# A change to a kernel

A Trainium2 kernel in raw Bass. Each change is traced through the code before it is run; then its result is given, and at the end why.

## The inputs

From the reference program:

~~~python
kernel_name = 'mk_vit_tower_d2_tok_img256_r4_19ad4b'
~~~

The reference program's inputs, by name, type and shape:

~~~text
x: float32 [2, 64, 64, 64]
L0_tok_conv1_w: float32 [16, 64]
L0_tok_conv1_b: float32 [16]
L0_tok_bn_gamma: float32 [16]
L0_tok_bn_beta: float32 [16]
L0_tok_bn_mean: float32 [16]
L0_tok_bn_var: float32 [16]
L0_tok_conv2_w: float32 [9, 16]
L0_tok_conv2_b: float32 [9]
L0_attn_Wq: float32 [64, 64]
L0_attn_bq: float32 [64]
L0_attn_Wk: float32 [64, 64]
L0_attn_bk: float32 [64]
L0_attn_Wv: float32 [64, 64]
L0_attn_bv: float32 [64]
L0_attn_beta: float32 [2]
L0_ffn_Wr: float32 [64, 8]
L0_ffn_W1s: float32 [64, 256]
L0_ffn_b1s: float32 [256]
L0_ffn_W2s: float32 [256, 64]
L0_ffn_b2s: float32 [64]
L0_ffn_W1p: float32 [8, 64, 256]
L0_ffn_b1p: float32 [8, 256]
L0_ffn_W2p: float32 [8, 256, 64]
L0_ffn_b2p: float32 [8, 64]
L1_attn_Wqkv: float32 [64, 192]
L1_attn_bqkv: float32 [192]
L1_ffn_ln1_w: float32 [64]
L1_ffn_ln2_w: float32 [64]
L1_ffn_wq: float32 [64, 64]
L1_ffn_wk: float32 [32, 64]
L1_ffn_wv: float32 [32, 64]
L1_ffn_wo: float32 [64, 64]
L1_ffn_router_w: float32 [8, 64]
L1_ffn_w1: float32 [8, 170, 64]
L1_ffn_w2: float32 [8, 64, 170]
L1_ffn_w3: float32 [8, 170, 64]
~~~

## The kernel

This version passes the check below. Parts that the changes do not touch are left out, as marked.

~~~python
from contextlib import ExitStack
import numpy as np
import concourse.bass as bass
from concourse import mybir
ALU = mybir.AluOpType
ACT = mybir.ActivationFunctionType
F32 = mybir.dt.float32
BF16 = mybir.dt.bfloat16
AX = mybir.AxisListType
P = 128
B = 2
C = 64
S = 64
N = C * S
NT = N // P
T = B * NT
QB = 512
NQ = N // QB
SUB = QB // P
CR = 16
TAPS = 9
NE = 8
F0 = 256
F1 = 170
NH, NKV, HD = 4, 2, 16
ALPHA = float(np.float32(0.99))
NEG = -1e30
def stage_semaphores(nc, ctx, prefix):
# ... lines 29 to 33 left out
    def sem(name):
        taken.append(nc.alloc_semaphore(prefix + name))
        return taken[-1]
    return sem
def involution_stage(nc, t, H):
    POOL_T = 10
    DVE_T = NT - POOL_T
    CH = B * N // QB
    with ExitStack() as ctx:
        sb = lambda n, s, d=F32: ctx.enter_context(nc.sbuf_tensor(n, s, d))
        ps = lambda n, s, d=F32: ctx.enter_context(nc.psum_tensor(n, s, d))
        sem = stage_semaphores(nc, ctx, "")
        rows = [sb(f"x_rows{i}", [P, B, NT, S + 2]) for i in range(3)]
# ... lines 47 to 59 left out
        rows_in = [sem("rows_in0"), sem("rows_in1")]
# ... lines 61 to 66 left out
        half = CH // 2
        with nc.Block() as block:
            @block.sync
            def _(sp):
# ... lines 71 to 95 left out
            def _(pe):
# ... lines 97 to 113 left out
            def _(act):
# ... lines 115 to 150 left out
            def _(pool):
# ... lines 152 to 154 left out
            def _(dve):
# ... lines 156 to 168 left out
def norm_stage(nc, name, H, XT, ident, centred, eps, gain=None, U=None, paired=False):
    turns = U is None
# ... lines 171 to 173 left out
    with ExitStack() as ctx:
        sb = lambda n, s, d=F32: ctx.enter_context(nc.sbuf_tensor(name + n, s, d))
        sem = stage_semaphores(nc, ctx, name)
# ... lines 177 to 183 left out
        def rows(x, g):
# ... lines 185 to 189 left out
        with nc.Block() as block:
            @block.vector
            def _(dve):
# ... lines 193 to 221 left out
            def _(act):
# ... lines 223 to 243 left out
            def _(pe):
# ... lines 245 to 255 left out
MAX_ROW = 32
BIAS_ROWS = MAX_ROW + 3
QUERY_PARTS, KEY_PARTS = (0, 0, 1, 0, 2, 1), (0, 1, 0, 2, 0, 1)
def attention0_steps():
    steps = [("k", c) for c in range(N // 1024)] + [("q", 0)]
# ... lines 261 to 289 left out
    last = B * NQ - 1
# ... lines 291 to 295 left out
def attention0_stage(nc, t, H, XT, identb):
    steps = attention0_steps()
    blocks = B * NQ
    PROBS = 4
    setup = [s for s in steps if s[0] in "kqv"]
    with ExitStack() as ctx:
        sb = lambda n, s, d=F32: ctx.enter_context(nc.sbuf_tensor("at0_" + n, s, d))
        ps = lambda n, s, d=F32: ctx.enter_context(nc.psum_tensor("at0_" + n, s, d))
        sem = stage_semaphores(nc, ctx, "at0_")
        QT, QH, QL = sb("QT", [P, B, N]), sb("QH", [P, B, N], BF16), sb("QL", [P, B, N], BF16)
        KT, KH, KL = sb("KT", [P, B, N // 2]), sb("KH", [P, B, N // 2], BF16), sb("KL", [P, B, N // 2], BF16)
# ... lines 307 to 311 left out
        fin_rhs, ones = sb("ident_twice", [P, C]), sb("ones", [P, 1])
# ... lines 313 to 315 left out
        mx = sb("mx", [P, 2, SUB, N // 1024, 2])
        nm = sb("nm", [P, 3, SUB])
        nm_p = sb("nm_parts", [P, SUB, C + MAX_ROW + 4], BF16)
        sums = sb("sums", [P, QB])
        total = sb("total", [P, 2, 2, QB])
        rec, scaled = sb("rec", [P, SUB]), sb("scaled", [P, SUB, C])
        exp_ps = [ps(f"exp_ps{i}", [P, 2, QB]) for i in range(2)]
        max_ps = ps("max_ps", [P, 2, QB])
        o_ps = ps("o_ps", [P, QB])
        fin_ps = ps("fin_ps", [P, QB])
# ... lines 326 to 330 left out
        max_mm, max_read, nm_step, nm_ready = sem("max_mm"), sem("max_read"), sem("nm_step"), sem("nm_ready")
        nm_turned, nm_rows = sem("nm_turned"), sem("nm_rows")
        exp_mm, exp_done, pv_mm, total_step = sem("exp_mm"), sem("exp_done"), sem("pv_mm"), sem("total_step")
        o_copied, fin_mm, fin_read, fin_step = sem("o_copied"), sem("fin_mm"), sem("fin_read"), sem("fin_step")
        scratch = [nc.dram_tensor(f"at0_bias_part{i}", (P, P), BF16, kind="Internal").ap() for i in range(3)]
        turned = fin_ps[0:C + BIAS_ROWS, :].bitcast(BF16)
        fin = fin_ps[:, 0:SUB * (C + 1)].rearrange("p (s c) -> p s c", s=SUB)
        loads_w = 8
        half = lambda a, rows=C: slice(a * C, a * C + rows)
        with nc.Block() as block:
            @block.sync
            def _(sp):
# ... lines 343 to 361 left out
            def _(pe):
                pe.wait_ge(w_in, 16 * (loads_w - 1))
                n_setup = n_max = n_exp = n_pv = 0
                def setup_bank_free():
                    if n_setup >= 2:
                        kind, c = setup[n_setup - 2]
                        pe.wait_ge({"k": kh_ready, "q": qt_ready, "v": v_ready}[kind], c + 1)
                for step in steps:
                    if step[0] in "kqv":
                        c = step[1]
                        bank = exp_ps[n_setup % 2]
# ... lines 373 to 393 left out
                    elif step[0] == "max":
                        _, g, i = step
# ... lines 396 to 428 left out
                    elif step[0] == "exp":
                        _, g, u = step
# ... lines 431 to 446 left out
                    elif step[0] == "pv":
                        _, g, u = step
                        pe.wait_ge(exp_done, n_pv + 1)
                        if u == 0 and g:
                            pe.wait_ge(o_copied, g)
# ... lines 452 to 454 left out
                        mm.then_inc(pv_mm, 1)
                        n_pv += 1
                    elif step[0] == "fin":
                        g = step[1]
                        pe.wait_ge(o_copied, g + 1)
                        pe.wait_ge(total_step, UNITS * (g + 1))
                        pe.wait_ge(nm_rows, 2 * min(g + 2, blocks))
# ... lines 462 to 467 left out
                        mm.then_inc(fin_mm, 1)
            @block.scalar
            def _(act):
                act.wait_ge(w_in, 16 * (loads_w - 1))
                n_setup = n_exp = 0
                for step in steps:
                    if step[0] == "k":
                        c = step[1]
                        act.wait_ge(k_mm, c + 1)
                        bank = exp_ps[n_setup % 2]
                        cols = slice(c * QB, (c + 1) * QB)
                        act.activation(KT[:, :, cols], bank[:, :, :], ACT.Identity, bias=bias[:, 1:2]).then_inc(kt_ready, 1)
                        act.activation(KH[:, :, cols], bank[:, :, :], ACT.Identity, bias=bias[:, 1:2]).then_inc(kh_ready, 1)
                    elif step[0] == "q":
                        c = step[1]
                        act.wait_ge(qt_ready, c + 1)
                        cols = slice(c * QB, (c + 1) * QB)
                        act.activation(QH[:, :, cols], QT[:, :, cols], ACT.Copy).then_inc(qh_ready, 1)
                    elif step[0] == "exp":
                        n = n_exp
                        act.wait_ge(exp_mm, n + 1)
                        if n >= PROBS:
                            block_no, unit = divmod(n - PROBS, UNITS)
                            act.wait_ge(pv_mm, n - PROBS + 1)
                            act.wait_ge(total_step, block_no * UNITS + max(unit, 1))
                        act.activation(probs[:, n % PROBS, :, :], exp_ps[n % 2][:, :, :], ACT.Exp).then_inc(exp_done, 1)
                        n_exp += 1
                    elif step[0] == "out":
                        g = step[1]
                        act.wait_ge(pv_mm, UNITS * (g + 1))
                        if g:
                            act.wait_ge(fin_mm, g)
                        act.activation(sums[:, :], o_ps[:, :], ACT.Copy).then_inc(o_copied, 1)
# ... lines 501 to 503 left out
            def _(pool):
                pool.memset(QB_rows[:, :], 0.0).then_inc(rows_zero, 1)
                pool.memset(nm_p[:, :, :], 0.0).then_inc(nm_zero, 1)
                pool.memset(ones[:, :], 1.0).then_inc(nm_zero, 1)
                n_exp = 0
                for step in steps:
                    if step[0] == "q":
                        c = step[1]
                        pool.wait_ge(qh_ready, c + 1)
                        cols = slice(c * QB, (c + 1) * QB)
                        pool.tensor_tensor(QL[:, :, cols], QT[:, :, cols], QH[:, :, cols],
                                           ALU.subtract).then_inc(ql_ready, 1)
                    elif step[0] == "exp":
                        _, g, u = step
# ... lines 518 to 522 left out
                        pool.wait_ge(exp_done, n + 1)
                        if u == 1:
                            if g >= 2:
                                pool.wait_ge(fin_mm, g - 1)
# ... lines 527 to 537 left out
            def _(dve):
# ... lines 539 to 549 left out
                for step in steps:
                    if step[0] == "k":
                        c = step[1]
                        cols = slice(c * QB, (c + 1) * QB)
                        dve.wait_ge(kt_ready, c + 1)
                        dve.wait_ge(kh_ready, c + 1)
                        dve.tensor_tensor(KL[:, :, cols], KT[:, :, cols], KH[:, :, cols], ALU.subtract).then_inc(kl_ready, 1)
# ... lines 557 to 568 left out
                    elif step[0] == "max":
                        _, g, i = step
# ... lines 571 to 573 left out
                        dve.tensor_reduce(mx[:, g % 2, s, cp, :], max_ps[:, :, :], AX.X, ALU.max).then_inc(max_read, 1)
                    elif step[0] == "close":
                        g = step[1]
                        if g:
                            dve.wait_ge(nm_turned, g)
                        dve.wait_ge(max_read, MAX_STEPS * (g + 1))
# ... lines 580 to 591 left out
                    elif step[0] == "turn":
                        g = step[1]
                        j = g % NQ
                        dve.wait_ge(nm_turned, g + 1)
                        for a in range(2):
                            rows = slice(a * C + MAX_ROW, a * C + MAX_ROW + 3)
                            dve.tensor_copy(QB_rows[rows, j * QB:(j + 1) * QB], turned[rows, 0:QB]).then_inc(nm_rows, 1)
                    elif step[0] == "fin":
                        g = step[1]
                        tile = g * SUB
                        dve.wait_ge(fin_mm, g + 1)
                        dve.reciprocal(rec[:, :], fin[:, :, C]).then_inc(fin_step, 1)
                        dve.wait_ge(fin_step, 2 * g + 1)
                        dve.tensor_tensor(scaled[:, :, :], fin[:, :, 0:C],
                                          rec[:, :].unsqueeze(2).broadcast_to([P, SUB, C]), ALU.mult).then_inc(fin_read, 1)
                        dve.wait_ge(fin_read, g + 1)
                        dve.tensor_tensor(H[:, tile:tile + SUB, :], H[:, tile:tile + SUB, :], scaled[:, :, :],
                                          ALU.add).then_inc(fin_step, 1)
                    if step[0] in "kqv":
                        n_setup += 1
# ... lines 612 to 621 stand in the diff
        for h in range(NH):
            for s in range(SUB):
# ... lines 624 to 678 stand in the diff
        elif step == "proj":
# ... lines 680 to 686 stand in the diff
                 for n in TURN_SEQUENCE}
    with ExitStack() as ctx:
        sb = lambda n, s, d=F32: ctx.enter_context(nc.sbuf_tensor("at1_" + n, s, d))
        ps = lambda n, s, d=F32: ctx.enter_context(nc.psum_tensor("at1_" + n, s, d))
        sem = stage_semaphores(nc, ctx, "at1_")
        QT, KT = sb("QT", [P, B, NQ, NH, QB], BF16), sb("KT", [P, B, NKV, N], BF16)
        V = sb("V", [P, B, NT, NKV, 32])
        w = sb("wqkv", [2 * C, P])
        wo = sb("wo", [P, NH * (C + 1)])
        mask = sb("mask", [P, 2, P], BF16)
        cos, sin = sb("cos", [P, NT, HD // 2]), sb("sin", [P, NT, HD // 2])
        qk = sb("qk", [P, QK_BUFS, SUB, NH + NKV, HD])
        turn_v, turn_g = sb("turn_v", [P, 2, SUB, NH + NKV, HD // 2]), sb("turn_g", [P, 2, SUB, NH + NKV, HD // 2])
        QA, KA = sb("QA", [P, 2, SUB, NH, 6, HD], BF16), sb("KA", [P, 2, SUB, NKV, 6, HD], BF16)
        probs = sb("probs", [P, PROBS, 2, QB])
        mx = sb("mx", [P, 2, R, NQ])
        nm = sb("nm", [P, M_PARTS, R])
        nm_p = sb("nm_parts", [P, M_PARTS, R], BF16)
        nm_t = sb("nm_turned", [M_PARTS * R, P], BF16)
        sums = sb("sums", [P, QB])
# ... lines 707 to 726 stand in the diff
            im, n = TURN_SEQUENCE[i]
            r = qk[:, i % QK_BUFS, :, :, :]
            lo, hi = r[:, :, :, 0:HD // 2], r[:, :, :, HD // 2:HD]
            table = lambda x: x[:, n * SUB:(n + 1) * SUB, :].unsqueeze(2).broadcast_to([P, SUB, NH + NKV, HD // 2])
            lo_sin, hi_sin = tmp[:, 0, :, :, :], tmp[:, 1, :, :, :]
            qa, ka = QA[:, i % 2, :, :, :, :], KA[:, i % 2, :, :, :, :]
            q, k = r[:, :, 0:NH, :], r[:, :, NH:NH + NKV, :]
            eng.wait_ge(slot_done, proj_slot[i] + 1)
            eng.tensor_tensor(lo_sin, lo, table(sin), ALU.mult).then_inc(step_sem, 1)
            eng.tensor_tensor(hi_sin, hi, table(sin), ALU.mult).then_inc(step_sem, 1)
            eng.wait_ge(step_sem, own + 2)
            eng.tensor_tensor(lo, lo, table(cos), ALU.mult).then_inc(step_sem, 1)
            eng.tensor_tensor(hi, hi, table(cos), ALU.mult).then_inc(step_sem, 1)
            eng.wait_ge(step_sem, own + 4)
            eng.tensor_tensor(lo, lo, hi_sin, ALU.subtract).then_inc(step_sem, 1)
            eng.tensor_tensor(hi, hi, lo_sin, ALU.add).then_inc(step_sem, 1)
            eng.wait_ge(step_sem, own + 6)
            if i >= 2:
                eng.wait_ge(slot_mm, turn_slot[i - 2] + 2)
            for s in (0, 1, 2):
                eng.tensor_copy(qa[:, :, :, s, :], q).then_inc(step_sem, 1)
            for s in (0, 3, 5):
                eng.tensor_copy(ka[:, :, :, s, :], k).then_inc(step_sem, 1)
            eng.wait_ge(step_sem, own + 12)
            eng.tensor_tensor(q, q, qa[:, :, :, 0, :], ALU.subtract).then_inc(step_sem, 1)
            eng.tensor_tensor(k, k, ka[:, :, :, 0, :], ALU.subtract).then_inc(step_sem, 1)
            eng.wait_ge(step_sem, own + 14)
            for s in (3, 4):
                eng.tensor_copy(qa[:, :, :, s, :], q).then_inc(step_sem, 1)
            for s in (1, 4):
                eng.tensor_copy(ka[:, :, :, s, :], k).then_inc(step_sem, 1)
            eng.wait_ge(step_sem, own + 18)
            eng.tensor_tensor(q, q, qa[:, :, :, 3, :], ALU.subtract).then_inc(step_sem, 1)
            eng.tensor_tensor(k, k, ka[:, :, :, 1, :], ALU.subtract).then_inc(step_sem, 1)
            eng.wait_ge(step_sem, own + 20)
            eng.tensor_copy(qa[:, :, :, 5, :], q).then_inc(step_sem, 1)
            eng.tensor_copy(ka[:, :, :, 2, :], k).then_inc(step_sem, 1)
            eng.wait_ge(step_sem, own + 22)
            return own + 22
        def wait_roped(eng, i):
            if i < ROPE_ON_VECTOR:
                eng.wait_ge(roped_v, i + 1)
            else:
                eng.wait_ge(roped_g, i - ROPE_ON_VECTOR + 1)
        with nc.Block() as block:
            @block.sync
# ... lines 773 to 778 stand in the diff
                        row = QT[ROWS + p:ROWS + p + 1, im, q, :, :].rearrange("p h (s t) -> p (h s) t", s=SUB)
                        sp.dma_start(row, nm_t[p * R:(p + 1) * R, :]).then_inc(rows_in, 16)
                sp.wait_ge(rows_in, 16 * M_PARTS * blocks)
# ... lines 782 to 796 stand in the diff
                        slot_free()
                        for k in range(SUB):
                            mm = pe.matmul(exp_ps[slot % 2][:, 0, k * P:(k + 1) * P],
                                           XT[half(im), (m * SUB + k) * P:(m * SUB + k + 1) * P], w[half(im), :],
                                           start=True, stop=True)
                        mm.then_inc(slot_mm, 1)
                        slot += 1
                    elif step == "turn":
                        wait_roped(pe, n)
                        for src, count in ((QA, NH), (KA, NKV)):
                            slot_free()
                            for h in range(count):
                                for k in range(SUB):
                                    mm = pe.transpose(bits(exp_ps[slot % 2])[:, (h * SUB + k) * P:(h * SUB + k + 1) * P],
                                                      src[:, n % 2, k, h, :, :].rearrange("p s d -> p (s d)"), identb[:, :])
                            mm.then_inc(slot_mm, 1)
                            slot += 1
                    elif step == "max":
                        im, q = BLOCK_ORDER[n]
# ... lines 816 to 824 stand in the diff
                            mm = pe.matmul(bank[:, keys - P:keys], identb[:, :], mask[:, 0, :], start=False, stop=True)
                        mm.then_inc(max_mm, 1)
# ... lines 827 to 842 stand in the diff
                            mm = pe.matmul(bank[:, c0:QB], KT[0:ROWS + M_PARTS, im, g, k * P:(k + 1) * P],
                                           QT[0:ROWS + M_PARTS, im, q, 2 * g + a, c0:QB],
                                           start=True, stop=k < SUB * q)
                            if k >= SUB * q:
                                mm = pe.matmul(bank[:, c0:c0 + P], identb[:, :], mask[:, 1, :], start=False, stop=True)
                        mm.then_inc(slot_mm, 1)
                        slot += 1
                    elif step == "pv":
                        im, q = BLOCK_ORDER[n]
                        c0 = max(0, i - SUB * q) * P
                        pe.wait_ge(slot_done, unit_slot[n, 2 * i + 1] + 1)
                        if i == 0 and n:
                            pe.wait_ge(o_copied, n)
                        for h in range(NH):
                            unit = first_unit[n] + 2 * i + h // 2
                            mm = pe.matmul(o_ps[32 * h:32 * h + 32, c0:QB], V[:, im, i, h // 2, :],
                                           probs[:, unit % PROBS, h % 2, c0:QB], start=(i == 0),
                                           stop=(i == SUB * (q + 1) - 1))
# ... lines 861 to 870 stand in the diff
                act.wait_ge(filled, 2)
                for step, n, i in steps:
                    if step == "proj":
                        im, m = TURN_SEQUENCE[n]
                        act.wait_ge(slot_mm, slot + 1)
                        if n >= QK_BUFS:
                            wait_roped(act, n - QK_BUFS)
                        src = exp_ps[slot % 2][:, 0, :].rearrange("p (t h d) -> p t h d", t=SUB, d=HD)
                        act.activation(qk[:, n % QK_BUFS, :, :, :], src[:, :, 0:NH + NKV, :], ACT.Copy)
                        act.activation(V[:, im, m * SUB:(m + 1) * SUB, :, 0:HD], src[:, :, NH + NKV:, :],
                                       ACT.Copy).then_inc(slot_done, 1)
                        slot += 1
                    elif step == "turn":
                        im, m = TURN_SEQUENCE[n]
                        rows = QT[0:ROWS, im, m, :, :], KT[0:ROWS, im, :, m * QB:(m + 1) * QB]
                        for dst, count in zip(rows, (NH, NKV)):
                            act.wait_ge(slot_mm, slot + 1)
                            act.activation(dst, bits(exp_ps[slot % 2])[:, 0:count * QB]
                                           .rearrange("p (h q) -> p h q", h=count), ACT.Copy).then_inc(slot_done, 1)
                            slot += 1
                    elif step == "exp":
                        im, q = BLOCK_ORDER[n]
                        c0 = max(0, i // NKV - SUB * q) * P
                        act.wait_ge(slot_mm, slot + 1)
                        if units >= PROBS:
                            act.wait_ge(pv_mm, (units - PROBS) // 2 + 1)
                        act.activation(probs[:, units % PROBS, :, c0:QB], exp_ps[slot % 2][:, :, c0:QB], ACT.Exp,
                                       scale=HD ** -0.5).then_inc(slot_done, 1)
                        slot += 1
                        units += 1
                    elif step == "out":
# ... lines 902 to 914 stand in the diff
                pool.wait_ge(filled, 1)
                pool.memset(V[:, :, :, :, HD:HD + 1], 1.0).then_inc(filled, 1)
                pool.wait_ge(w_in, 16 * len(loads))
                own = 0
                for step, n, i in steps:
                    if step == "rope" and n >= ROPE_ON_VECTOR:
                        own = rope(pool, rope_g, own, turn_g, n)
                        pool.sem_inc(roped_g, 1)
                    elif step == "fin" and i == SUB - 1:
                        im, q = BLOCK_ORDER[n]
                        x = heads[:, :, :, 0:C]
                        u = U[:, im * NT + q * SUB:im * NT + (q + 1) * SUB, :]
                        pool.wait_ge(rec_ready, n + 1)
                        pool.tensor_tensor(x, x, rec[:, :, :].unsqueeze(3).broadcast_to([P, SUB, NH, C]),
                                           ALU.mult).then_inc(head_step, 1)
                        pool.wait_ge(head_step, HEAD_STEPS * n + 1)
                        pool.tensor_tensor(x[:, :, 0:2, :], x[:, :, 0:2, :], x[:, :, 2:4, :], ALU.add).then_inc(head_step, 1)
                        pool.wait_ge(head_step, HEAD_STEPS * n + 2)
                        pool.tensor_tensor(x[:, :, 0, :], x[:, :, 0, :], x[:, :, 1, :], ALU.add).then_inc(head_step, 1)
                        pool.wait_ge(head_step, HEAD_STEPS * n + 3)
                        pool.tensor_tensor(u, u, x[:, :, 0, :], ALU.add).then_inc(head_step, 1)
                pool.wait_ge(head_step, HEAD_STEPS * blocks)
            @block.vector
            def _(dve):
                dve.wait_ge(w_in, 16 * len(loads))
                own = chain = maxes = 0
                def nm_done(ins):
                    nonlocal chain
                    ins.then_inc(nm_step, 1)
                    chain += 1
                    dve.wait_ge(nm_step, chain)
                for step, n, i in steps:
                    if step == "rope" and n < ROPE_ON_VECTOR:
                        own = rope(dve, rope_v, own, turn_v, n)
                        dve.sem_inc(roped_v, 1)
# ... lines 950 to 976 stand in the diff
GATE_PARTS, BIAS_PARTS = (0, 0, 0, 1, 1, 2), (0, 1, 2, 0, 1, 0)
def moe_steps(per_block, shared):
    blocks = N // QB
    total = blocks * per_block
    steps = [("logits", 0, 0)]
    for b in range(total + 7):
        if b < total:
            steps.append(("up", b, 0))
        nb, k = divmod(b - 2 - shared, per_block)
# ... lines 986 to 998 left out
        if k == per_block - 1 and 0 <= nb < blocks:
            steps.append(("fin", nb, 0))
    return steps
def moe_stage(nc, name, t, H, XT, ident, identb, size, shared, gated, denom_eps, residual=None, out=None):
    E = NE + shared
    NB = N // QB
    HT = -(-E * size // P)
    PER = HT if gated else HT // 2
    TPU = 1 if gated else 2
# ... lines 1008 to 1013 stand in the diff
        sb = lambda n, s, d=F32: ctx.enter_context(nc.sbuf_tensor(name + n, s, d))
        ps = lambda n, s, d=F32: ctx.enter_context(nc.psum_tensor(name + n, s, d))
        sem = stage_semaphores(nc, ctx, name)
        wr = sb("router", [2 * C, NE])
        w1 = sb("w1", [2 * C, PER, 2, P])
        w2 = sb("w2", [P, HT, C])
        pick = sb("pick", [2 * C, PER - shared, P], BF16)
        b1 = None if gated else sb("b1", [P, HT])
# ... lines 1022 to 1028 left out
        gate_t = sb("gate_t", [2 * C, N], BF16)
        logits = sb("logits", [P, T, NE])
        g = {n: sb("g_" + n, [P, T, NE]) for n in ("p", "eq", "oh", "p2")}
        col = sb("cols", [P, 4, T])
# ... lines 1033 to 1036 left out
        gate_ps = ps("gate_ps", [P, B, QB])
        o_ps = ps("o_ps", [P, QB])
        fin_ps = ps("fin_ps", [P, QB])
        rank_in, w_in, logits_mm, logits_in = sem("rank_in"), sem("w_in"), sem("logits_mm"), sem("logits_in")
        gate_step, exp_ready, cols_zero = sem("gate_step"), sem("exp_ready"), sem("cols_zero")
        cols_ready, turned, gate_in = sem("cols_ready"), sem("turned"), sem("gate_in")
# ... lines 1043 to 1045 left out
        o_copied, fin_mm, fin_read, mixed = sem("o_copied"), sem("fin_mm"), sem("fin_read"), sem("mixed")
        out_written = sem("out_written")
        half = lambda a, rows=C: slice(a * C, a * C + rows)
        loads = [(w1[half(a), :, :, :], "w1") for a in range(2)] + [(pick[half(a), :, :], "pick") for a in range(2)]
        loads += [(w2[:, :, :], "w2")] + ([] if gated else [(b1[:, :], "b1"), (b2[:, 0, :], "b2")])
        fin = fin_ps[:, :].rearrange("p (s b c) -> p s b c", s=SUB, b=B)
# ... lines 1052 to 1056 left out
        with nc.Block() as block:
            @block.sync
            def _(sp):
                for a in range(2):
                    sp.dma_start(wr[half(a), :], t[name + "router"]).then_inc(rank_in, 16)
                sp.dma_start(rank[:, :], t["rank"].broadcast_to([P, NE])).then_inc(rank_in, 16)
# ... lines 1063 to 1079 left out
            def _(pe):
                fins = turns = 0
                for step, n, i in steps:
                    nb, k = divmod(n, PER)
                    cols = slice(nb * QB, (nb + 1) * QB)
                    if step == "logits":
                        pe.wait_ge(rank_in, 16 * 3)
                        for j in range(NT):
                            for a in range(B):
                                bank = first_ps[a] if j < SUB else later_ps[a]
# ... lines 1090 to 1103 left out
                    elif step == "turn":
# ... lines 1105 to 1107 left out
                        if fins:
                            pe.wait_ge(fin_read, fins)
                        for s in range(SUB):
                            j = n * SUB + s
                            mm = pe.transpose(turned_ps[:, s * P:(s + 1) * P],
                                              gate_cols[:, B * j:B * (j + 1), :].rearrange("p b r -> p (b r)"), identb[:, :])
                        mm.then_inc(turned, 1)
                        turns += 1
                    elif step == "gate":
                        m = gates_to(n)
                        pe.wait_ge(gate_in, nb + 1)
                        if m > 1:
                            pe.wait_ge(weighted, m - 1)
# ... lines 1121 to 1127 stand in the diff
                        if k == 0 and nb:
                            pe.wait_ge(o_copied, nb)
                        if k == 0 and not gated:
                            pe.wait_ge(gate_in, nb + 1)
                            pe.wait_ge(b2_in, 16 * 2 * len(BIAS_PARTS))
                            for a in range(B):
                                pe.matmul(o_ps[half(a), :], b2_rows[half(a, GR), :], gate_t[half(a, GR), cols],
                                          start=True, stop=False)
                        if k < shared:
# ... lines 1137 to 1144 left out
                    elif step == "fin":
                        pe.wait_ge(o_copied, n + 1)
                        pe.wait_ge(gate_in, turns)
                        if fins:
                            pe.wait_ge(fin_read, fins)
# ... lines 1150 to 1152 left out
                        mm.then_inc(fin_mm, 1)
                        fins += 1
            @block.scalar
            def _(act):
                def exponentials(nb):
                    rows = slice(nb * SUB * B, (nb + 1) * SUB * B)
                    act.wait_ge(gate_step, GATE_STEPS * nb + 2)
                    act.activation(g["p"][:, rows, :], g["p"][:, rows, :], ACT.Exp).then_inc(exp_ready, 1)
                for step, n, i in steps:
                    k = n % PER
                    if step == "logits":
                        for c, (t0, t1) in enumerate(((0, SUB), (SUB, NT))):
                            act.wait_ge(logits_mm, c + 1)
                            for b in range(B):
                                src = (later_ps if c else first_ps)[b][:, t0 * NE:t1 * NE]
                                act.activation(logits[:, B * t0:B * t1, :].rearrange("p (t b) e -> p b t e", b=B)[:, b],
                                               src.rearrange("p (t e) -> p t e", e=NE), ACT.Copy).then_inc(logits_in, 1)
# ... lines 1170 to 1185 left out
                    elif step == "turn":
                        act.wait_ge(turned, n + 1)
                        act.activation(gate_t[:, n * QB:(n + 1) * QB], turned_ps[:, 0:QB], ACT.Copy).then_inc(gate_in, 1)
                    elif step == "out":
                        act.wait_ge(down_mm, (n + 1) * PER)
                        if n:
                            act.wait_ge(fin_mm, n)
                        act.activation(o_sb[:, :], o_ps[:, :], ACT.Copy).then_inc(o_copied, 1)
            @block.gpsimd
            def _(pool):
# ... lines 1196 to 1204 left out
            def _(dve):
# ... lines 1206 to 1220 left out
                def gating(nb, piece):
                    rows = slice(nb * SUB * B, (nb + 1) * SUB * B)
# ... lines 1223 to 1272 left out
                for step, n, i in steps:
# ... lines 1274 to 1293 left out
                    elif step == "fin":
                        blk = slice(n * SUB, (n + 1) * SUB)
                        dve.wait_ge(fin_mm, n + 1)
# ... lines 1297 to 1304 left out
def linear_attention_stage(nc, t, H, XT):
    NBL = 2 * NQ
    with ExitStack() as ctx:
        sb = lambda n, s, d=F32: ctx.enter_context(nc.sbuf_tensor("lin_" + n, s, d))
        ps = lambda n, s, d=F32: ctx.enter_context(nc.psum_tensor("lin_" + n, s, d))
        sem = stage_semaphores(nc, ctx, "lin_")
# ... lines 1311 to 1324 left out
        w_in, proj, q_ready, k_ready, kv_ready, kd_ready, qd_ready = (
# ... lines 1326 to 1332 left out
        with nc.Block() as block:
            @block.sync
            def _(sp):
# ... lines 1336 to 1338 left out
            def _(pe):
# ... lines 1340 to 1382 left out
            def _(act):
# ... lines 1384 to 1397 left out
            def _(dve):
# ... lines 1399 to 1440 left out
def tower(nc, t, out):
    with ExitStack() as ctx:
# ... lines 1443 to 1445 left out
        identb = sb("identb", [P, P], BF16)
        gains = sb("gains", [2 * C, 2])
        ident_in, gains_in, ident_cast = (
            ctx.enter_context(nc.semaphore(n)) for n in ("ident_in", "gains_in", "ident_cast"))
        with nc.Block() as block:
            @block.sync
            def _(sp):
# ... lines 1453 to 1457 left out
            def _(dve):
# ... lines 1459 to 1475 left out
def final_stages(nc, t, H, ident, identb, gains, out):
    with ExitStack() as ctx:
        U = ctx.enter_context(nc.sbuf_tensor("U", [P, T, C], F32))
# ... lines 1479 to 1491 left out
def key_bias_rows():
# ... lines 1493 to 1495 left out
    for _ in range(3):
        parts.append(rest.astype(low_type))
        rest = rest - parts[-1].astype(np.float32)
    rows = np.zeros((2, BIAS_ROWS, N), low_type)
    rows[:, 0:4 * len(KEY_PARTS)] = np.concatenate([parts[k] for k in KEY_PARTS])
    rows[0, MAX_ROW:MAX_ROW + 3] = 1
    tiles = rows.reshape(2, BIAS_ROWS, NT // 2, 2, P)
# ... lines 1503 to 1518 left out
    after = (n[None, :] > n[:, None]) * np.float32(NEG)
# ... lines 1520 to 1532 left out
def gate_picks(size, shared):
    experts = NE + shared
    units = -(-NE * size // P) * P
# ... lines 1536 to 1597 left out
~~~

## The check

Each version is built for the chip and then run in the instruction-level simulator with its race detector on. The run must end, and the outputs must be finite and agree with the reference within bounds. A version can fail by a data race, a semaphore race, a deadlock, NaN or inf, wrong values, a read of memory that it has not written, or a refusal by the build. The simulator fills memory that was never written with NaN and refuses most reads of bytes that still belong to an earlier tile.

## Change 1, to the kernel above

~~~diff
--- before.py
+++ after.py
@@ -612,10 +612,10 @@
                 dve.wait_ge(fin_step, 2 * blocks)
 TURN_SEQUENCE = ((0, 0), (0, 1), (0, 2), (0, 3), (0, 4), (1, 0), (0, 5), (1, 1), (0, 6), (1, 2), (1, 3), (0, 7), (1, 4), (1, 5),
                  (1, 6), (1, 7))
-TURNS_IN_BLOCK = (1, 1, 2, 2, 3, 3, 2)
 BLOCK_ORDER = [(0, q) for q in range(NQ)] + [(1, q) for q in reversed(range(NQ))]
 ROPE_ON_VECTOR = 2
 QK_BUFS = 4
+MAX_BUFS = 3
 def score_tiles(q):
     tiles = []
     for c in range(q + 1):
@@ -624,55 +624,138 @@
                 tiles.append((h, s, c, (s + 1) * P if c == q else QB, c == q))
     return tiles
 def attention1_steps():
-    steps = []
-    def turn(i):
-        steps.append(("turn", i, 0))
-        if i + 2 < len(TURN_SEQUENCE):
-            steps.append(("rope", i + 2, 0))
-        if i + QK_BUFS < len(TURN_SEQUENCE):
-            steps.append(("proj", i + QK_BUFS, 0))
-    steps += [("proj", i, 0) for i in range(QK_BUFS)] + [("rope", i, 0) for i in range(2)]
-    turn(0)
-    steps += [("max", 0, i) for i in range(len(score_tiles(0)))]
-    steps.append(("close", 0, 0))
-    turn(1)
-    steps.append(("rows", 0, 0))
-    turned = 2
-    for g, (im, q) in enumerate(BLOCK_ORDER):
-        last = g + 1 == len(BLOCK_ORDER)
-        units = 2 * SUB * (q + 1)
-        tiles = 0 if last else len(score_tiles(BLOCK_ORDER[g + 1][1]))
-        turns = TURNS_IN_BLOCK[g] if g < len(TURNS_IN_BLOCK) else 0
-        turn_at = [units * (j + 1) // (turns + 1) for j in range(turns)]
-        done = 0
-        for u in range(units):
+    reach, free, LEAD = 0.2, 0.13, 1.0
+    steps, units, slots_done, exp_done, tile_done = [], [], [], [], []
+    pe = act = dve = pool = 0.0
+    roped, rows_ready, closed_at = {}, {}, {}
+    turned = pv = out = fin = 0
+    blocks = len(BLOCK_ORDER)
+    last_block_of = {r: g for g, r in enumerate(BLOCK_ORDER)}
+    units = [(g, u) for g, (_, q) in enumerate(BLOCK_ORDER) for u in range(2 * SUB * (q + 1))]
+    pairs = [(g, k) for g, (_, q) in enumerate(BLOCK_ORDER) for k in range(SUB * (q + 1))]
+    tiles = [(g, i) for g, (_, q) in enumerate(BLOCK_ORDER) for i in range(len(score_tiles(q)))]
+    pv_end, out_end, rows, closed = {}, {}, 0, 0
+    needs = {r: max(j for j, (im, m) in enumerate(TURN_SEQUENCE) if im == r[0] and m <= r[1]) for r in BLOCK_ORDER}
+    def behind():
+        g, i = tiles[len(tile_done)]
+        if len(exp_done) == len(units) or g <= units[len(exp_done)][0]:
+            return 1.0
+        done = units[len(exp_done)][1] / (2 * SUB * (BLOCK_ORDER[g - 1][1] + 1) - 4)
+        return 1.0 if done > i / len(score_tiles(BLOCK_ORDER[g][1])) else 0.0
+    def slot_at():
+        return slots_done[-2] + free if len(slots_done) >= 2 else 0.0
+    def through_act(cost, done):
+        nonlocal act
+        act = max(act, pe + reach) + cost
+        done.append(act)
+    def rope(i):
+        nonlocal pool, dve
+        if i < ROPE_ON_VECTOR:
+            dve = max(dve, pe) + 8.0
+            roped[i] = dve + reach
+        else:
+            pool = max(pool, pe) + 12.0
+            roped[i] = pool + reach
+        steps.append(("rope", i, 0))
+    def project(i):
+        nonlocal pe
+        pe = max(pe, slot_at()) + 1.0
+        through_act(0.9, slots_done)
+        steps.append(("proj", i, 0))
+    for i in range(QK_BUFS):
+        project(i)
+    rope(0)
+    rope(1)
+    while fin < blocks * SUB:
+        ready = []
+        if len(tile_done) < len(tiles):
+            g, i = tiles[len(tile_done)]
+            last = i == len(score_tiles(BLOCK_ORDER[g][1])) - 1
+            if needs[BLOCK_ORDER[g]] < turned and (not last or rows >= g):
+                at = tile_done[-MAX_BUFS] + free if len(tile_done) >= MAX_BUFS else 0.0
+                ready.append((max(pe, at), dve - LEAD * behind(), "max"))
+        if len(exp_done) < len(units) and len(exp_done) < 4 + 2 * pv:
+            g, u = units[len(exp_done)]
+            if g in rows_ready:
+                ready.append((max(pe, slot_at(), rows_ready[g]), act, "exp"))
+        if pv < len(pairs) and len(exp_done) >= 2 * pv + 2:
+            g, k = pairs[pv]
+            last = k == SUB * (BLOCK_ORDER[g][1] + 1) - 1
+            if (k or g <= out) and (not last or fin >= g * SUB):
+                at = max(pe, exp_done[2 * pv + 1] + free, out_end.get(g - 1, 0.0) if k == 0 else 0.0)
+                full = len(exp_done) >= 4 + 2 * pv
+                ready.append((at, at + (0.3 if full else 0.8), "pv"))
+        if turned < len(TURN_SEQUENCE) and roped.get(turned, 1e9) <= pe + 0.5:
+            ready.append((max(pe, roped[turned], slot_at()), 0.0, "turn"))
+        if rows < closed:
+            ready.append((max(pe, closed_at[rows] + reach, slot_at()), 0.0, "rows"))
+        if fin < out * SUB and fin // SUB in out_end:
+            ready.append((max(pe, out_end[fin // SUB] + reach, slot_at()), act + (-0.1 if pe > out_end[fin // SUB] + 4 * (fin % SUB + 1) else 0.4), "fin"))
+        if not ready:
+            pe = max(pe, min(roped[turned], 1e9)) if turned in roped else pe + 0.5
+            continue
+        soonest = min(at for at, _, _ in ready)
+        at, _, kind = min((r for r in ready if r[0] <= soonest + 0.05), key=lambda r: r[1])
+        pe = at
+        if kind == "max":
+            g, i = tiles[len(tile_done)]
+            _, _, _, keys, diagonal = score_tiles(BLOCK_ORDER[g][1])[i]
+            steps.append(("max", g, i))
+            pe += keys / 2400 + 0.01 + 0.1 * diagonal
+            dve = max(dve, pe + reach) + keys / 960 + 0.1
+            tile_done.append(dve)
+            if i == len(score_tiles(BLOCK_ORDER[g][1])) - 1:
+                steps.append(("close", g, 0))
+                dve += 1.6
+                closed_at[g] = dve
+                closed += 1
+        elif kind == "exp":
+            g, u = units[len(exp_done)]
+            q = BLOCK_ORDER[g][1]
+            cols = QB - max(0, u // NKV - SUB * q) * P
             steps.append(("exp", g, u))
-            if u < units - 3:
-                upto = -(-tiles * (u + 1) // (units - 3))
-                steps += [("max", g + 1, i) for i in range(done, upto)]
-                done = upto
-            for _ in range(turn_at.count(u)):
-                turn(turned)
-                turned += 1
-            if u % 2 and (g or u > 1):
-                if u > 1:
-                    steps.append(("pv", g, u // 2 - 1))
-                else:
-                    steps += [("pv", g - 1, SUB * (BLOCK_ORDER[g - 1][1] + 1) - 1), ("out", g - 1, 0)]
-            if g and 2 <= u < 2 + SUB:
-                steps.append(("fin", g - 1, u - 2))
-            if not last and u == units - 3:
-                steps.append(("close", g + 1, 0))
-            if not last and u == units - 1:
-                steps.append(("rows", g + 1, 0))
-    steps += [("pv", g, SUB * (q + 1) - 1), ("out", g, 0)]
-    return steps + [("fin", g, s) for s in range(SUB)]
+            pe += 2 * cols / 2400 + 0.02 + 0.2 * (u // NKV >= SUB * q)
+            through_act(0.17 + 2 * cols / 1200, exp_done)
+            slots_done.append(act)
+        elif kind == "pv":
+            g, k = pairs[pv]
+            q = BLOCK_ORDER[g][1]
+            steps.append(("pv", g, k))
+            pe += 4 * (QB - max(0, k - SUB * q) * P) / 2400 + 0.15
+            pv += 1
+            if k == SUB * (q + 1) - 1:
+                steps.append(("out", g, 0))
+                act = max(act, pe + reach) + 0.6
+                out_end[g] = act + free
+                out += 1
+        elif kind == "turn":
+            steps.append(("turn", turned, 0))
+            for cost in (1.9, 1.0):
+                pe = max(pe, slot_at()) + 0.8 * cost
+                through_act(cost, slots_done)
+            if turned + 2 < len(TURN_SEQUENCE):
+                rope(turned + 2)
+            if turned + QK_BUFS < len(TURN_SEQUENCE):
+                project(turned + QK_BUFS)
+            turned += 1
+        elif kind == "rows":
+            steps.append(("rows", rows, 0))
+            pe += 0.15
+            through_act(0.3, slots_done)
+            rows_ready[rows] = act + 3.0
+            rows += 1
+        else:
+            steps.append(("fin",) + divmod(fin, SUB))
+            pe += 0.55
+            through_act(0.42, slots_done)
+            fin += 1
+    return steps
 def attention1_stage(nc, t, U, XT, ident, identb):
     steps = attention1_steps()
     blocks = len(BLOCK_ORDER)
     ROWS, M_PARTS, PROBS = 6 * HD, 3, 4
     R = NH * SUB
-    slots, unit_slot, proj_slot, turn_slot = 0, {}, {}, {}
+    slots, unit_slot, proj_slot, turn_slot, fin_slot = 0, {}, {}, {}, {}
     for step, n, i in steps:
         if step == "exp":
             unit_slot[n, i] = slots
@@ -680,7 +763,9 @@
             proj_slot[n] = slots
         elif step == "turn":
             turn_slot[n] = slots
-        slots += {"exp": 1, "proj": 1, "turn": 2}.get(step, 0)
+        elif step == "fin":
+            fin_slot[n, i] = slots
+        slots += {"exp": 1, "proj": 1, "turn": 2, "rows": 1, "fin": 1}.get(step, 0)
     first_unit = np.cumsum([0] + [2 * SUB * (q + 1) for _, q in BLOCK_ORDER]).tolist()
     first_tile = np.cumsum([0] + [len(score_tiles(q)) for _, q in BLOCK_ORDER]).tolist()
     turned_to = {n: max(turn_slot[j] + 2 for j, (im, m) in enumerate(TURN_SEQUENCE) if im == n[0] and m <= n[1])
@@ -707,20 +792,18 @@
         heads = sb("heads", [P, SUB, NH, C + 1])
         rec = sb("rec", [P, SUB, NH])
         exp_ps = [ps(f"exp_ps{i}", [P, 2, QB]) for i in range(2)]
-        max_ps = [ps(f"max_ps{i}", [P, QB]) for i in range(2)]
-        o_ps, fin_ps = ps("o_ps", [P, QB]), ps("fin_ps", [P, QB])
+        max_ps = [ps(f"max_ps{i}", [P, QB]) for i in range(MAX_BUFS)]
+        o_ps = ps("o_ps", [P, QB])
         w_in, filled, slot_mm, slot_done = sem("w_in"), sem("filled"), sem("slot_mm"), sem("slot_done")
         rope_v, rope_g, roped_v, roped_g = sem("rope_v"), sem("rope_g"), sem("roped_v"), sem("roped_g")
         max_mm, max_read, nm_step, nm_ready = sem("max_mm"), sem("max_read"), sem("nm_step"), sem("nm_ready")
-        nm_turned, nm_copied, rows_in = sem("nm_turned"), sem("nm_copied"), sem("rows_in")
-        pv_mm, o_copied, fin_mm, fin_copied = sem("pv_mm"), sem("o_copied"), sem("fin_mm"), sem("fin_copied")
-        rec_ready, head_step = sem("rec_ready"), sem("head_step")
+        nm_copied, rows_in = sem("nm_copied"), sem("rows_in")
+        pv_mm, o_copied = sem("pv_mm"), sem("o_copied")
+        rec_ready, head_step, ones_in = sem("rec_ready"), sem("head_step"), sem("ones_in")
         half = lambda a: slice(a * C, (a + 1) * C)
         loads = [(w[half(0), :], t["at1_w"]), (w[half(1), :], t["at1_w"]), (cos[:, :, :], t["at1_cos"]),
-                 (sin[:, :, :], t["at1_sin"]), (wo[:, :], t["at1_wo"]), (mask[:, :, :], t["causal_mask"]),
-                 (KT[ROWS:ROWS + M_PARTS, :, :, :].rearrange("p b g n -> p (b g n)"),
-                  t["at1_ones"].broadcast_to([M_PARTS, B * NKV * N]))]
-        turned = fin_ps[0:M_PARTS * R, :].bitcast(BF16)
+                 (sin[:, :, :], t["at1_sin"]), (wo[:, :], t["at1_wo"]), (mask[:, :, :], t["causal_mask"])]
+        ones = KT[ROWS:ROWS + M_PARTS, :, :, :].rearrange("p b g n -> p (b g n)")
         bits = lambda bank: bank[0:ROWS, :, :].rearrange("p a q -> p (a q)").bitcast(BF16)
         HEAD_STEPS = 4
         def rope(eng, step_sem, own, tmp, i):
@@ -773,6 +856,7 @@
             def _(sp):
                 for dst, src in loads:
                     sp.dma_start(dst, src).then_inc(w_in, 16)
+                sp.dma_start(ones, t["at1_ones"].broadcast_to([M_PARTS, B * NKV * N])).then_inc(ones_in, 16)
                 for g, (im, q) in enumerate(BLOCK_ORDER):
                     sp.wait_ge(nm_copied, g + 1)
                     for p in range(M_PARTS):
@@ -782,15 +866,10 @@
             @block.tensor
             def _(pe):
                 pe.wait_ge(w_in, 16 * len(loads))
-                slot = maxes = rows = fins = 0
+                slot = maxes = 0
                 def slot_free():
                     if slot >= 2:
                         pe.wait_ge(slot_done, slot - 1)
-                def fin_bank_free():
-                    if rows:
-                        pe.wait_ge(nm_copied, rows)
-                    if fins:
-                        pe.wait_ge(fin_copied, fins)
                 for step, n, i in steps:
                     if step == "proj":
                         im, m = TURN_SEQUENCE[n]
@@ -816,9 +895,9 @@
                         h, s, c, keys, diagonal = score_tiles(q)[i]
                         if i == 0:
                             pe.wait_ge(slot_done, turned_to[im, q])
-                        if maxes >= 2:
-                            pe.wait_ge(max_read, maxes - 1)
-                        bank = max_ps[maxes % 2]
+                        if maxes >= MAX_BUFS:
+                            pe.wait_ge(max_read, maxes - MAX_BUFS + 1)
+                        bank = max_ps[maxes % MAX_BUFS]
                         mm = pe.matmul(bank[:, 0:keys], QT[0:ROWS, im, q, h, s * P:(s + 1) * P],
                                        KT[0:ROWS, im, h // 2, c * QB:c * QB + keys], start=True, stop=not diagonal)
                         if diagonal:
@@ -827,16 +906,17 @@
                         maxes += 1
                     elif step == "rows":
                         pe.wait_ge(nm_ready, n + 1)
-                        fin_bank_free()
-                        pe.transpose(turned[:, 0:P], nm_p[:, :, :].rearrange("p m r -> p (m r)"),
-                                     identb[:, :]).then_inc(nm_turned, 1)
-                        rows += 1
+                        slot_free()
+                        pe.transpose(exp_ps[slot % 2][0:M_PARTS * R, 0, :].bitcast(BF16)[:, 0:P],
+                                     nm_p[:, :, :].rearrange("p m r -> p (m r)"), identb[:, :]).then_inc(slot_mm, 1)
+                        slot += 1
                     elif step == "exp":
                         im, q = BLOCK_ORDER[n]
                         k, g = divmod(i, NKV)
                         c0 = max(0, k - SUB * q) * P
                         if i == 0:
                             pe.wait_ge(rows_in, 16 * M_PARTS * (n + 1))
+                            pe.wait_ge(ones_in, 16)
                         slot_free()
                         for a in range(2):
                             bank = exp_ps[slot % 2][:, a, :]
@@ -861,10 +941,10 @@
                         mm.then_inc(pv_mm, 1)
                     elif step == "fin":
                         pe.wait_ge(o_copied, n + 1)
-                        fin_bank_free()
-                        pe.matmul(fin_ps[:, 0:NH * (C + 1)], sums[:, i * P:(i + 1) * P], wo[:, :], start=True,
-                                  stop=True).then_inc(fin_mm, 1)
-                        fins += 1
+                        slot_free()
+                        pe.matmul(exp_ps[slot % 2][:, 0, 0:NH * (C + 1)], sums[:, i * P:(i + 1) * P], wo[:, :], start=True,
+                                  stop=True).then_inc(slot_mm, 1)
+                        slot += 1
             @block.scalar
             def _(act):
                 slot = units = 0
@@ -902,13 +982,24 @@
                         im, q = BLOCK_ORDER[n]
                         act.wait_ge(pv_mm, first_unit[n + 1] // 2)
                         if n:
-                            act.wait_ge(fin_mm, SUB * n)
+                            act.wait_ge(slot_mm, fin_slot[n - 1, SUB - 1] + 1)
                         act.activation(sums[:, :], o_ps[:, :], ACT.Copy).then_inc(o_copied, 1)
                     elif step == "fin":
-                        act.wait_ge(fin_mm, SUB * n + i + 1)
+                        act.wait_ge(slot_mm, slot + 1)
                         if i == 0 and n:
                             act.wait_ge(head_step, HEAD_STEPS * n)
-                        act.activation(heads[:, i, :, :].rearrange("p h c -> p (h c)"), fin_ps[:, 0:NH * (C + 1)], ACT.Copy).then_inc(fin_copied, 1)
+                        act.activation(heads[:, i, :, :].rearrange("p h c -> p (h c)"), exp_ps[slot % 2][:, 0, 0:NH * (C + 1)],
+                                       ACT.Copy).then_inc(slot_done, 1)
+                        slot += 1
+                    elif step == "rows":
+                        act.wait_ge(slot_mm, slot + 1)
+                        if n:
+                            act.wait_ge(rows_in, 16 * M_PARTS * n)
+                        act.activation(nm_t[:, :], exp_ps[slot % 2][0:M_PARTS * R, 0, :].bitcast(BF16)[:, 0:P],
+                                       ACT.Copy).then_inc(slot_done, 1)
+                        act.wait_ge(slot_done, slot + 1)
+                        act.sem_inc(nm_copied, 1)
+                        slot += 1
             @block.gpsimd
             def _(pool):
                 pool.memset(V[:, :, :, :, HD:32], 0.0).then_inc(filled, 1)
@@ -950,27 +1041,22 @@
                     elif step == "max":
                         h, s, c, keys, _ = score_tiles(BLOCK_ORDER[n][1])[i]
                         dve.wait_ge(max_mm, maxes + 1)
-                        dve.tensor_reduce(mx[:, n % 2, h * SUB + s, c:c + 1], max_ps[maxes % 2][:, 0:keys], AX.X,
+                        dve.tensor_reduce(mx[:, n % 2, h * SUB + s, c:c + 1], max_ps[maxes % MAX_BUFS][:, 0:keys], AX.X,
                                           ALU.max).then_inc(max_read, 1)
                         maxes += 1
                     elif step == "close":
                         q = BLOCK_ORDER[n][1]
                         dve.wait_ge(max_read, first_tile[n + 1])
                         if n:
-                            dve.wait_ge(nm_turned, n)
+                            dve.wait_ge(nm_copied, n)
                         nm_done(dve.tensor_reduce(nm[:, 0, :], mx[:, n % 2, :, 0:q + 1], AX.X, ALU.max, negate=True))
                         nm_done(dve.tensor_copy(nm_p[:, 0, :], nm[:, 0, :]))
                         nm_done(dve.tensor_tensor(nm[:, 1, :], nm[:, 0, :], nm_p[:, 0, :], ALU.subtract))
                         nm_done(dve.tensor_copy(nm_p[:, 1, :], nm[:, 1, :]))
                         nm_done(dve.tensor_tensor(nm[:, 2, :], nm[:, 1, :], nm_p[:, 1, :], ALU.subtract))
                         dve.tensor_copy(nm_p[:, 2, :], nm[:, 2, :]).then_inc(nm_ready, 1)
-                    elif step == "rows":
-                        dve.wait_ge(nm_turned, n + 1)
-                        if n:
-                            dve.wait_ge(rows_in, 16 * M_PARTS * n)
-                        dve.tensor_copy(nm_t[:, :], turned[:, 0:P]).then_inc(nm_copied, 1)
                     elif step == "fin" and i == SUB - 1:
-                        dve.wait_ge(fin_copied, SUB * (n + 1))
+                        dve.wait_ge(slot_done, fin_slot[n, i] + 1)
                         if n:
                             dve.wait_ge(head_step, HEAD_STEPS * n)
                         dve.reciprocal(rec[:, :, :], heads[:, :, :, C]).then_inc(rec_ready, 1)
@@ -1008,6 +1094,7 @@
     HB = 8 if gated else 6
     parts = (0, 1, 2) if gated else GATE_PARTS
     GR = len(parts) * E
+    GK = C
     steps = moe_steps(PER, shared)
     gates_to = lambda n: n // PER * (PER - shared) + max(n % PER - shared + 1, 0)
     with ExitStack() as ctx:
@@ -1121,7 +1208,7 @@
                         else:
                             pe.wait_ge(logits_in, 2 * B)
                         for a in range(B):
-                            mm = pe.matmul(gate_ps[:, a, :], pick[half(a, GR), k - shared, :], gate_t[half(a, GR), cols],
+                            mm = pe.matmul(gate_ps[:, a, :], pick[half(a, GK), k - shared, :], gate_t[half(a, GK), cols],
                                            start=True, stop=True)
                         mm.then_inc(gate_mm, 1)
                     elif step == "down":
~~~

### Trace

1. The diff, hunk by hunk.
- Constants: `TURNS_IN_BLOCK` goes, `MAX_BUFS = 3` arrives.
- `attention1_steps` becomes a simulated list scheduler, so the step order changes.
- Slot counting: "rows" and "fin" take one slot each; `fin_slot` is new.
- PSUM: three `max_ps`, no `fin_ps`. Semaphores `nm_turned`, `fin_mm`, `fin_copied` go; `ones_in` arrives. The ones load leaves `loads`.
- SP: the ones DMA increments `ones_in`.
- PE: `fin_bank_free` goes; max uses three banks; rows and fin write `exp_ps[slot % 2]`; exp waits for `ones_in`.
- ACT: "out" waits on `slot_mm`; fin reads `exp_ps`; rows copies to `nm_t` and increments `nm_copied`.
- DVE: max bank index, close waits on `nm_copied`, the rows copy goes, fin waits on `slot_done`.
- MoE: `GK = C` widens the gate matmul's contraction.

2. PSUM size. `exp_ps` is 2 x 4 KiB = 4 banks, `max_ps` 3, `o_ps` 1: 8 banks, exactly the 16 KiB per partition. The build has room.

3. Does the generator run and end? Five names receive five lists. `exp` needs `len(exp_done) < 4 + 2*pv` and its rows; `rows` needs `rows < closed`; the last max of g needs `rows >= g`; the last pv of g needs `fin >= 4g`; fin needs `out`. For g=0: max after turn 0, close 0, rows 0, exp 0..3, pv 0, and so on to the last pv, out 0, fin 0. With nothing ready and `turned` < 16, `pe` jumps to `roped[turned]` and the turn becomes ready. At `turned` = 16 the remaining chain always has a member ready. The loop ends with fin = 64. Every exp, pv and max is emitted, since fin 63 depends on them; `needs[(1,7)]` = 15 forces all 16 turns.

4. Can list order deadlock the engines? Each wait is tested for pointing at an earlier step.
- exp U waits for `pv_mm` >= (U-4)//2+1: U=4 needs 1 and the generator needs pv>=1; U=5 the same; U=6 needs 2, and 6 < 4+2pv gives 2.
- pv waits for the slot of unit 2i+1: `len(exp_done) >= 2*pv+2`. Block unit counts are even, so global pairs align.
- pv 0 of g waits for `o_copied` g: `g <= out`.
- "out" g waits for `fin_slot[g-1, 3]+1`: guaranteed by `fin >= g*SUB` at the last pv.
- close g waits for `nm_copied` g: rows g-1 is listed before it.
- rope i waits for turn i-2 and proj i; `rope(turned + 2)` follows the turn, and projects run four ahead. proj n waits for rope n-4, also earlier.
- fin n, i=0 waits for `head_step` 4n, from pool's work at fin n-1, i=3.
All point backwards, so no cycle is found.

5. Do slot numbers agree? The table gives exp 1, proj 1, turn 2, rows 1, fin 1. PE adds the same per step with one `slot_mm` increment per slot; ACT adds the same with one `slot_done` each. First trip: proj 0..3 are slots 0..3. Slot 2 waits for `slot_done` >= 1, slot 3 for >= 2: the previous user of each buffer is done. Turn 0 takes 4 and 5, waiting for 3 and 4. A middle slot s waits for s-1, meaning slots 0..s-2 are finished. Only ACT increments `slot_done` and only PE increments `slot_mm`, each in order.

6. Could PE write and ACT read the same bank? Adjacent slots use different bank pairs, and reuse waits for the ACT reader. The Trainium skill's page "PSUM — Partial Sum Buffer" makes any two engines on one bank and quadrant a collision; these waits order them. Rows writes 48 partitions by 128 bf16 columns and ACT reads precisely that. Fin writes and reads 4*65 = 260 fp32 columns, within one 512-column bank. The next exp opens its range with `start=True`, so leftover contents do not enter its sum.

7. Three max banks. Max m waits for `max_read` >= m-2: m=3 waits for 1, so tile 0 has been read from bank 0; m=4 waits for 2. DVE indexes with the same modulus. `mx[:, n % 2]` is reused by block n+2, after close n+1 and so after close n in DVE's list; `nm_done` had waited for its reduction.

8. Row path. PE waits for `nm_ready` n+1, transposes, and increments `slot_mm`. ACT waits for that and for `rows_in` 48n before overwriting `nm_t`. Is `act.sem_inc(nm_copied, 1)` early? `act.wait_ge(slot_done, slot + 1)` stands between; all ACT increments before it sum to slot, so slot+1 means this copy completed. SP then reads `nm_t`. DVE's close n+1 overwrites `nm_p` after `nm_copied` n+1, which follows the transpose.
Can later DMAs satisfy `rows_in` 48(n+1)? Group n+1 starts only after `nm_copied` n+2, and ACT had required 48(n+1) first. Three DMAs share a count, but every wait is for their full 48. No mix of groups can meet it.

9. Ones load. `w_in` waits are now for 16*6 = 96, all six loads. Rows 96..98 of `KT` have one reader, exp, guarded by `ones_in` 16 before unit 0. Max reads `0:ROWS`. ACT writes partitions 0..95 only, and the DMA writes others.

10. Sums, heads, rec. ACT overwrites `sums` for n after the last fin matmul of n-1 completed. Fin matmuls wait for `o_copied` n+1. ACT writes heads for n after `head_step` 4n, so pool has finished. DVE waits for `fin_slot[n,3]+1`, after all four heads copies, then writes `rec` after `head_step` 4n. Pool waits for `rec_ready`. These close for n=0, 1 and 15.

11. Legality: ACT reads PSUM as bf16 and writes SBUF, allowed for reads by the same PSUM page. The `exp_ps` view `[0:48, 0, :]` bitcast is 1024 bf16 wide, and 128 are taken.

12. MoE `GK` = 64 reads rows GR..63 of each half. `pick` rows: `loads` fills `pick[half(a), :, :]`, all 64. `gate_t` rows: ACT writes `gate_t[:, ...]` on all 128 partitions. Are the padding columns of `gate_cols` finite and zero? Its fill is left out; the semaphore `cols_zero` fits one, and the full-width transpose already read them before. The padding values of `pick` on the host are left out too; multiplied by zero gates they add nothing if finite. Partitions 64..127 are a valid row position. `gate_in` still orders the read after the copy.

13. No printed line yields a fault. The riskiest new access is ACT's rows copy into `nm_t`, with a separate `sem_inc`; `act.wait_ge(slot_done, slot + 1)` closes it. The remaining risk is the unprinted padding of `gate_cols` and `pick`. The forecast is a pass.

Verdict before the run: it passes the check (chance of passing: 87 in 100).

### Result

The version passed the check. It also gave the right result on a Trainium2 chip.

## Why change 1 passed

A near version deadlocked:

~~~text
DeadlockException: Deadlock detected!
simulate(): machine quiescent with 25 timeline(s) still parked — deadlock:
  core 0 I-12331: parked on SemWait { wait: SyncWait { sync_type: semaphore, id: 115, ant_name: Some("at1_nm_copied"), wait_mode: sem_ge_imm, wait_value: Some(5), wait_reg: None }, receive_overhead_ns: 0 }
  core 0 I-14021: parked on SemWait { wait: SyncWait { sync_type: semaphore, id: 106, ant_name: Some("at1_slot_done"), wait_mode: sem_ge_imm, wait_value: Some(142), wait_reg: None }, receive_overhead_ns: 29 }
[cut]
~~~

From that version to this one:

~~~diff
--- before.py
+++ after.py
@@ -671,5 +671,6 @@
         if len(tile_done) < len(tiles):
             g, i = tiles[len(tile_done)]
-            if needs[BLOCK_ORDER[g]] < turned and g <= closed + 1:
+            last = i == len(score_tiles(BLOCK_ORDER[g][1])) - 1
+            if needs[BLOCK_ORDER[g]] < turned and (not last or rows >= g):
                 at = tile_done[-MAX_BUFS] + free if len(tile_done) >= MAX_BUFS else 0.0
                 ready.append((max(pe, at), dve - LEAD * behind(), "max"))
@@ -680,5 +681,6 @@
         if pv < len(pairs) and len(exp_done) >= 2 * pv + 2:
             g, k = pairs[pv]
-            if k or g <= out:
+            last = k == SUB * (BLOCK_ORDER[g][1] + 1) - 1
+            if (k or g <= out) and (not last or fin >= g * SUB):
                 at = max(pe, exp_done[2 * pv + 1] + free, out_end.get(g - 1, 0.0) if k == 0 else 0.0)
                 full = len(exp_done) >= 4 + 2 * pv
@@ -689,5 +691,5 @@
             ready.append((max(pe, closed_at[rows] + reach, slot_at()), 0.0, "rows"))
         if fin < out * SUB and fin // SUB in out_end:
-            ready.append((max(pe, out_end[fin // SUB] + reach, slot_at()), act + 0.4, "fin"))
+            ready.append((max(pe, out_end[fin // SUB] + reach, slot_at()), act + (-0.1 if pe > out_end[fin // SUB] + 4 * (fin % SUB + 1) else 0.4), "fin"))
         if not ready:
             pe = max(pe, min(roped[turned], 1e9)) if turned in roped else pe + 0.5
~~~

The most fragile part is the order the new `attention1_steps` emits. PE, ACT, Pool and DVE walk that one list in order, while SP walks `BLOCK_ORDER` for the row DMAs, so a wait on another engine's step is safe when an earlier entry meets it.

Close n waits `dve.wait_ge(nm_copied, n)`, which needs rows n-1. The last max tile, and so the close, is held by `(not last or rows >= g)`. "out" n waits for `fin_slot[n - 1, SUB - 1] + 1`, which needs the fins of n-1. The last pv, which emits "out", is held by `(not last or fin >= g * SUB)`.

The near version lacked both guards. The third changed line only alters the priority of "fin", which shifts the order but guarantees nothing. The near version's `g <= closed + 1` was always true, since the next unfinished block has g equal to `closed`. An "out" ahead of the earlier fins makes ACT wait for a later PE slot, and when that slot is far enough ahead PE parks in `slot_free` on `slot_done`. A close ahead of its rows entry parks DVE on `nm_copied`, which can stop PE through `max_read`, or ACT through `head_step`.

The message shows waits for `at1_nm_copied` 5 and `at1_slot_done` 142. The first fits close 5, or SP waiting for rows 4; the second is likely PE. The printed part does not name the engines, so which guard's absence bit first is not pinned. The rule comes from the code.

The trace in hindsight. The forecast was right. Step 4 decided it: with the conditions read in step 3, it matched "out" to `fin >= g*SUB` and close to the preceding rows entry, precisely the two guards the near version lacked. Recounted: 8 banks, 64 fins, 48 transposed partitions, 260 fin columns, `w_in` 96, `max_read` 1 and 2 for tiles 3 and 4. Step 12 rested on left-out lines for the contents of `gate_cols` and `pick`; the pass settles that the widened read gives right values here. The chip run is a separate result and also came out right.

To carry over. When a generated step list drives several in-order engines, check for each cross-engine wait that the generator's readiness condition forces the producing step earlier, especially for steps appended automatically such as "close" and "out". Test whether each guard can ever be false.
